# A change to a kernel

A Trainium2 kernel in raw Bass for eight cores. Each change is traced through the code before it is run; then its result is given, and at the end why.

## The inputs

From the reference program:

~~~python
kernel_name = 'mk_vit_tower_cls_d1_tok_img4096_r4_7762e8'
~~~

The reference program's inputs, by name, type and shape, before any split over the cores:

~~~text
x: float32 [32, 128, 64, 2]
cls_tok: float32 [1, 1, 1024]
L0_tok_log_dt: float32 [128, 2]
L0_tok_Lambda: float32 [64, 2]
L0_attn_wq: float32 [1024, 1024]
L0_attn_wk: float32 [256, 1024]
L0_attn_wv: float32 [256, 1024]
L0_attn_wo: float32 [1024, 1024]
L0_ffn_bases: int8 [4, 1024, 1024]
L0_ffn_alphas: float32 [4, 1024, 1]
~~~

## The kernel

This version passes the check below. Parts that the changes do not touch are left out, as marked.

~~~python
import math
from contextlib import ExitStack
import numpy as np
import concourse.bass as bass
from concourse import mybir
F32 = mybir.dt.float32
F32R = mybir.dt.float32r
BF16 = mybir.dt.bfloat16
ALU = mybir.AluOpType
ACT = mybir.ActivationFunctionType
AX = mybir.AxisListType
P = 128
NCORES = 8
BATCH = 32
NB = BATCH // NCORES
T = 128
H = T
D = 1024
NS = 64
IC = D // P
HD = 32
GROUPS = 4
KVW = 256
ROWS = NB * T
NA, NC, ND = 16, 8, 8
NBT = NC * ND
EPS_TOK = 1e-7
EPS_LN = 1e-5
TWO_PI = 2.0 * math.pi
MAGIC = 1.5 * 2.0**23
TURN = 6.283185
NEG = -1.0e30
SCALE = 1.0 / math.sqrt(HD)
K = 4
OB = P // K
NPARTS = 3
PW = 256
# ... lines 38 to 40 left out
HC = 8
STEPS = H // HC
XK = 3
QUARTER = STEPS // 4
CW = 32
def host_constants(core):
    top = np.arange(P) < NS
# ... lines 48 to 58 stand in the diff
    c["mask"] = np.where(k <= q, 0.0, NEG).astype(np.float32)
    inv = 1.0 / 10000.0 ** (np.arange(0, HD, 2, dtype=np.float32) / HD)
    f = np.arange(T + 1, dtype=np.float32)[:, None] * inv[None, :].astype(np.float32)
    emb = np.concatenate([f, f], axis=-1)[1:]
    cos, sin = np.cos(emb).T, np.sin(emb).T
# ... lines 64 to 66 left out
def need(engine, semaphore, value):
    if value > 0:
        engine.wait_ge(semaphore, value)
def quarter_columns(t, blocks, quarter):
    return t[:, blocks, :].rearrange("p i (b q h) -> p i b q h", b=NB, q=4)[:, :, :, quarter, :]
def load_rows(sp, mem, io, steps, dst, loaded):
    for k in range(XK):
        sp.wait_ge(mem["tok_stored"][k], 16 * len(range(k, steps.stop, XK)))
    first, count = steps.start % QUARTER * HC * NB, len(steps) * HC * NB
    src = io["x_tok"][steps.start * HC:steps.stop * HC].rearrange("h b n -> (h b) n")
    sp.dma_start(dst[first:first + count, :], src).then_inc(loaded, 16)
def prelude(nc, mem, io):
    CHUNKS = D // P
# ... lines 80 to 136 stand in the diff
        alpha_part = sb("alpha_part", [P, NBLK, NPARTS], BF16)
        delta = sb("p_delta", [P, OB])
        deltab = sb("p_deltab", [P, OB], BF16)
        pick = sb("pick", [P, NBLK * NPARTS, OB], BF16)
# ... lines 141 to 180 stand in the diff
        u_ready = sem("p_u_ready")
        multiplied = sem("p_multiplied")
        evicted = sem("p_evicted")
        tok_stored = mem["tok_stored"]
        rows_loaded = [sem(f"p_rows_loaded{i}") for i in range(2)]
        half_ready = sem("p_half_ready")
# ... lines 187 to 193 stand in the diff
        low_ready = sem("p_low_ready")
        block = ctx.enter_context(nc.Block())
        def tile_parts(t, half):
            i = slice(4 * half, 4 * half + 4)
# ... lines 198 to 212 stand in the diff
                    eshift[:, e0:e0 + ne].unsqueeze(1).broadcast_to([P, H, ne]))
        cut = lambda t, i, n: grid(t[:, i * HC * n:(i + 1) * HC * n], n)
        def b_product(C, Dd, i):
            return (cut(C, i, NC).unsqueeze(3).broadcast_to([P, HC, NC, ND]),
                    cut(Dd, i, ND).unsqueeze(2).broadcast_to([P, HC, NC, ND]))
        def g_product(U, A, i):
            return (cut(U, i, NB).unsqueeze(3).broadcast_to([P, HC, NB, NA]),
                    cut(A, i, NA).unsqueeze(2).broadcast_to([P, HC, NB, NA]))
        b_view = lambda t: t.rearrange("p (h c d) -> p h c d", h=HC, c=NC)
        g_view = lambda t: t.rearrange("p (h c a) -> p h c a", h=HC, c=NB)
# ... lines 223 to 232 stand in the diff
            for half in range(2):
                there, here = slice(NS * half, NS * half + NS), slice(NS * (1 - half), NS * (1 - half) + NS)
                sp.dma_start(w2[there], io["W"][here]).then_inc(w_loaded, 16)
            def store_weights(p):
                sp.wait_ge(wf_copied, 2 * p + 2)
                sp.dma_start(io["wf"][p], wfs[p % 2][:]).then_inc(wf_stored[p % 2], 16)
            store_weights(0)
            store_weights(1)
            for name in ("ident", "mask", "rope"):
# ... lines 242 to 248 stand in the diff
                    sp.wait_ge(wf_stored[q % 2], 32)
                    load_rows(sp, mem, io, steps, rows[q + 1], rows_loaded[q])
                else:
                    sp.wait_ge(turned, 2)
# ... lines 253 to 260 stand in the diff
                    n = PANEL_AFTER.index(i)
                    sp.dma_start(mem["stage"][n][:], io["panels"][n]).then_inc(mem["panel_loaded"][n], 16)
# ... lines 263 to 329 stand in the diff
                             mem["w1"][:, 0].rearrange("p i n -> p (i n)").bitcast(F32),
# ... lines 331 to 396 stand in the diff
                    for half in range(2):
                        act.wait_ge(turned, 2 * t + half + 1)
                        high, _, source = tile_parts(t, half)
                        nc.scalar.activation(high, source, ACT.Copy).then_inc(high_ready, 1)
# ... lines 401 to 406 stand in the diff
        def _(dve):
            n = [0]
            def link(ins):
                n[0] += 1
# ... lines 411 to 499 stand in the diff
                    high, low, source = tile_parts(t, half)
                    V.tensor_tensor(low, source, high.bitcast(F32), ALU.subtract).then_inc(low_ready, 1)
            for i in range(STEPS):
                if i == LOW_AFTER:
# ... lines 504 to 518 stand in the diff
                            ALU.subtract).then_inc(mem["split_low"], 1)
# ... lines 520 to 555 stand in the diff
                        wide = r.stop
                        for k in range(4):
                            c = (4 * half + k) * P
                            last = nc.tensor.transpose(pX[half][:, k * wide:(k + 1) * wide], rows[t][r, c:c + P],
                                                       mem["ident"][r, 0:wide])
                        last.then_inc(turned, 1)
UNIT = [(0, 0), (1, 0), (0, 1), (1, 1)] + [(b, kb) for b in range(2, NB) for kb in range(2)]
UNITS = len(UNIT)
KEY_PARTS = (slice(0, 2), slice(2, 4))
CLS = NB
VECTOR_SPLITS = range(F_PANEL - 1)
STATS = {"ns": "n", "ms": "m"}
# ... lines 568 to 608 left out
    last = UNITS - 1
# ... lines 610 to 618 left out
    bank, before, latest, turn = {}, {}, {}, 0
# ... lines 620 to 636 left out
def transformer(nc, mem, io):
# ... lines 638 to 650 left out
    with ExitStack() as ctx:
        sb = lambda n, s, d=F32: ctx.enter_context(nc.sbuf_tensor(n, s, d))
        sem = lambda n: ctx.enter_context(nc.semaphore(n))
# ... lines 654 to 659 left out
        xc = mem["xc"]
# ... lines 661 to 667 left out
        rstd = [sb(f"rstd{i}", [P, 1]) for i in range(2)]
        minus_half = mem["minus_half"]
        with ExitStack() as early:
            QT = early.enter_context(nc.sbuf_tensor("QT", [P, IC, ROWS], F32))
# ... lines 672 to 676 left out
        V = sb("V", [P, NB, KVW // HD, VE])
# ... lines 678 to 683 left out
        top = [sb(f"top{i}", [P, 16]) for i in range(2)]
# ... lines 685 to 691 left out
        pS = [ctx.enter_context(nc.psum_tensor(f"pS{j}", [P, 4 * T], F32)) for j in range(2)]
        pT = [ctx.enter_context(nc.psum_tensor(f"pT{j}", [P, 4 * T], F32)) for j in range(2)]
# ... lines 694 to 699 left out
        var_ready = sem("var_ready")
        rstd_ready = sem("rstd_ready")
# ... lines 702 to 862 left out
        def _(dve):
            V_ = nc.vector
            n = [0]
            def link(ins):
                n[0] += 1
                ins.then_inc(chain, 1)
                dve.wait_ge(chain, n[0])
# ... lines 870 to 907 left out
            for step in SEQ:
# ... lines 909 to 958 left out
                elif number is not None:
# ... lines 960 to 982 left out
                    else:
# ... lines 984 to 986 left out
                        V_.tensor_tensor(res, bank[0:CW, 0:width], res, ALU.add).then_inc(item_taken, 1)
        @block.tensor
        def _(pe):
# ... lines 990 to 996 left out
            X = (th, tl)
            C = (ch, cl)
            def key_part(block, quarters):
                W = (wh[place_of(K_PANEL)], wl[place_of(K_PANEL)])
# ... lines 1001 to 1004 left out
            def item(step):
# ... lines 1006 to 1010 left out
                if panel is not None:
                    pe.wait_ge(split_low, panel + 1)
                    W = (wh[place_of(panel)], wl[place_of(panel)])
# ... lines 1014 to 1057 left out
                last.then_inc(item_ready, 1)
            for step in SEQ:
# ... lines 1060 to 1065 left out
                elif kind == "sc":
# ... lines 1067 to 1075 left out
                    last.then_inc(scored, 1)
                elif kind == "t":
# ... lines 1078 to 1083 left out
                    last.then_inc(pt_ready, 1)
                elif kind == "pv":
# ... lines 1086 to 1094 left out
                    last.then_inc(pv_done, 1)
def build(nc, io):
    with ExitStack() as ctx:
        io["x_tok"] = nc.dram_tensor("x_tok", [H, NB, D], F32, kind="Internal").ap()
        io["wf"] = nc.dram_tensor("wf", [D // PW, P, IC, PW], F32, kind="Internal").ap()
        mem = {"stage": [ctx.enter_context(nc.sbuf_tensor(f"stage{i}", [P, IC * PW], F32)) for i in range(2)],
               "panel_loaded": [ctx.enter_context(nc.semaphore(f"panel_loaded{i}")) for i in range(2)]}
        for name, shape in (("xc", [P, D]), ("ident", [P, P]), ("mask", [P, T]), ("rope", [P, 2 * T]), ("minus_half", [P, 1])):
            mem[name] = ctx.enter_context(nc.sbuf_tensor(name, shape, F32))
        with ExitStack() as early:
            mem["mag"] = early.enter_context(nc.sbuf_tensor("mag", [P, 2 * IC * PW], F32))
# ... lines 1106 to 1109 left out
        mem["last_tokens"] = ctx.enter_context(nc.sbuf_tensor("last_tokens", [P, HC * NBT], F32))
        mem["xn"] = [ctx.enter_context(nc.sbuf_tensor(f"xn{i}", [P, D], F32)) for i in range(2)]
        for name in ("const_loaded", "xc_loaded", "split_high", "split_low"):
            mem[name] = ctx.enter_context(nc.semaphore(name))
        mem["tok_stored"] = [ctx.enter_context(nc.semaphore(f"tok_stored{i}")) for i in range(XK)]
        mem["rows_loaded"] = [ctx.enter_context(nc.semaphore(f"rows_loaded{i}")) for i in range(2)]
        prelude(nc, mem, io)
        transformer(nc, mem, io)
def kernel(x, cls_tok, L0_tok_log_dt, L0_tok_Lambda, L0_attn_wq, L0_attn_wk, L0_attn_wv, L0_attn_wo,
# ... lines 1119 to 1121 left out
    lay = np.ascontiguousarray
    f = lambda a: np.asarray(a)
    heads = lambda w: w.reshape(2, 4, GROUPS, HD, -1).transpose(0, 2, 1, 3, 4).reshape(D, -1)
    wq, wk, wv, wo = f(L0_attn_wq), f(L0_attn_wk), f(L0_attn_wv), f(L0_attn_wo)
# ... lines 1126 to 1128 left out
    turn = lambda a, c, axis: np.concatenate(np.split(a, [P * c], axis=axis)[::-1], axis=axis)
    cores = []
    for c in range(NCORES):
        bases = turn(turn(f(L0_ffn_bases), c, 1), c, 2)
        alphas = turn(f(L0_ffn_alphas), c, 1)
# ... lines 1134 to 1146 stand in the diff
    for name, a in cores[0].items():
        io[name] = nc.dram_tensor("in_" + name, a.shape, mybir.dt.from_np(a.dtype), kind="ExternalInput").ap()
    io["out"] = nc.dram_tensor("out_tokens", (NB, T, D), F32, kind="ExternalOutput").ap()
    io["out_cls"] = nc.dram_tensor("out_cls", (CW, P), F32, kind="ExternalOutput").ap()
# ... lines 1151 to 1157 left out
~~~

## The check

Each version is built for the chip and then run in the instruction-level simulator with its race detector on. The run must end, and the outputs must be finite and agree with the reference within bounds. A version can fail by a data race, a semaphore race, a deadlock, NaN or inf, wrong values, a read of memory that it has not written, or a refusal by the build. The simulator fills memory that was never written with NaN and refuses most reads of bytes that still belong to an earlier tile.

## Change 1, to the kernel above

~~~diff
--- before.py
+++ after.py
@@ -48,11 +48,13 @@
     c = {}
     a_first = P // NBT * core
     e = np.concatenate([np.arange(ND), ND * np.arange(NC), NBT * ((np.arange(NA) + a_first) % NA)])
-    c["exps"] = np.tile(e.astype(np.float32), (P, 1))
+    exps = np.tile(e.astype(np.float32), (P, 1))
     half_pi = math.pi / 2
-    upper = [-TURN, half_pi, -TURN, 0, -1, 1, half_pi, 1, -1]
-    lower = [TURN, 0, -TURN, half_pi, 1, -1, half_pi, -1, 1]
-    c["signs"] = np.array([upper if x else lower for x in top], np.float32)
+    root = math.sqrt(EPS_TOK) / 2
+    upper = [-TURN, half_pi, -TURN, 0, -1, 1, half_pi, 1, -1, root, EPS_LN]
+    lower = [TURN, 0, -TURN, half_pi, 1, -1, half_pi, -1, 1, root, EPS_LN]
+    signs = np.array([upper if x else lower for x in top], np.float32)
+    c["small"] = np.concatenate([exps, signs], axis=1)
     c["ident"] = np.eye(P, dtype=np.float32)
     c["delta"] = np.tile(np.eye(OB, dtype=np.float32), (K, 1))
     q, k = np.arange(T)[:, None], np.arange(T)[None, :]
@@ -80,57 +82,60 @@
     PER = P // OB
     NBASE = 4
     DEEP = 3
+    LATE = 6
     START = (0, 2 * QUARTER - 1, 3 * QUARTER - 1)
-    SQUARE, NORM, TURN_ROWS, MEAN, HIGH, RSTD = 1, 2, 4, 4, 5, 5
+    SQUARE, NORM, TURN_ROWS, HIGH, RSTD = 1, 2, 4, 5, 5
     LOW_AFTER = 9
     after = lambda i, lag: [t for t, first in enumerate(START) if min(first + lag, STEPS - 1) == i]
     before = lambda i, lag: [t for t, first in enumerate(START) if min(first + lag, STEPS) == i]
     PANEL_AFTER = (2, 6)
-    VECTOR_B2 = (3, 7, 11)
     SPLIT_AFTER = (6, 10)
+    CHUNK_AFTER = {0: LATE, 2: LATE + 1}
+    STORE_AFTER = 3
     with ExitStack() as ctx:
         sb = lambda n, s, d=F32: ctx.enter_context(nc.sbuf_tensor(n, s, d))
         sem = lambda n: ctx.enter_context(nc.semaphore(n))
+        NE = ND + NC + NA
+        NSMALL = 2 + NE + 11
         logdt = sb("logdt", [P, 2, H])
         dt = sb("dt", [P, 2, H])
-        lam = sb("lam", [P, 2])
-        NE = ND + NC + NA
-        exps = sb("p_exps", [P, NE])
+        small = sb("small", [P, NSMALL])
+        lam, exps, signs = small[:, 0:2], small[:, 2:2 + NE], small[:, 2 + NE:NSMALL]
         eshift = sb("eshift", [P, NE])
-        signs = sb("p_signs", [P, 9])
         g = sb("g", [P, 5])
+        lam2 = sb("lam2", [P, 2])
         a = sb("a", [P, 2, H])
         turns = sb("turns", [P, H])
         z = sb("z", [P, 2, 2, H])
-        SZ = {"Y": 4 * H, "D": H * ND, "C": H * NC, "A": H * NA}
-        OFF = {"Y": 0, "D": 4 * H, "C": 4 * H + H * ND, "A": 4 * H + H * (ND + NC)}
-        PH = sum(SZ.values())
-        phase = sb("phase", [P, PH])
+        SZ = {"D": H * ND, "C": H * NC, "A": H * NA}
+        OFF = {"D": 0, "C": H * ND, "A": H * (ND + NC)}
+        phase = sb("phase", [P, sum(SZ.values())])
+        phase_y = sb("phase_y", [P, 4 * H])
         mag = mem["mag"]
-        D1 = sb("D1", [P, H * ND])
+        D1a = sb("D1a", [P, H * ND])
         C1 = sb("C1", [P, H * NC])
         C2 = sb("C2", [P, H * NC])
         A1 = sb("A1", [P, H * NA])
-        D2 = phase[:, OFF["D"]:OFF["D"] + SZ["D"]]
-        A2 = phase[:, OFF["A"]:OFF["A"] + SZ["A"]]
-        em = sb("em", [P, 2, H])
         early = lambda k, first, n: mem["stage"][k][:, first:first + n]
+        two = lambda t: t.rearrange("p (r h) -> p r h", r=2)
         sin_y = early(1, 0, 4 * H)
-        tmp = [early(1, (4 + 2 * i) * H, 2 * H).rearrange("p (r h) -> p r h", r=2) for i in range(4)]
+        tanh = two(early(1, 4 * H, 2 * H))
+        half2 = two(early(1, 6 * H, 2 * H))
+        tanh2 = early(1, 8 * H, H)
+        root2 = early(1, 9 * H, H)
+        den = early(1, 10 * H, H)
+        inv = early(1, 11 * H, H)
         w1, w2 = early(1, 12 * H, H * NB), early(0, 0, H * NB)
         ut = early(0, H * NB, H * NB)
-        nd_re = sb("nd_re", [P, 2, H])
-        nd_im = sb("nd_im", [P, 2, H])
-        y = sb("y", [P, 2, H])
-        y2 = sb("y2", [P, 3, H])
-        F = sb("F", [P, 2, H])
-        FS = sb("FS", [P, 2, H])
-        U1 = sb("U1", [P, H * NB])
+        m = sb("m", [P, 2, 2, H])
+        cr = sb("cr", [P, 2, H])
+        cp = sb("cp", [P, 2, H])
         U2 = sb("U2", [P, H * NB])
         work = sb("work", [P, 4 * DEEP, HC * NBT])
         B1, B2, G, G2 = ([work[:, DEEP * k + i, :] for i in range(DEEP)] for k in range(4))
         whole = work[:].rearrange("p k n -> p (k n)")
-        xk = [mem["last_tokens"][0:NB * NA, :] if i == (STEPS - 1) % XK else sb(f"xk{i}", [NB * NA, HC * NBT])
+        PAIRS = HC // 2
+        xk = [(mem["last_tokens"] if i == (STEPS - 1) % XK else sb(f"xk{i}", [P, PAIRS * NBT]))[:, 0:PAIRS * NBT]
               for i in range(XK)]
         NBLK = D // OB
         alpha = [sb(f"alpha{i}", [P, NBLK]) for i in range(NPARTS)]
@@ -141,40 +146,57 @@
         base = [t[:].rearrange("p (b n) -> p b n", b=PER) for t in mem["base"]]
         wfs = [sb(f"wfs{i}", [P, IC, PW]) for i in range(2)]
         rows = [mem["xn"][0]] + [wfs[t % 2][:].rearrange("p i n -> p (i n)")[:, 0:D] for t in range(2)]
-        unused = mag[:, IC * PW:IC * PW + D]
+        unused = D1a
         total = sb("p_total", [P, 1])
         mean = sb("p_mean", [P, 1])
+        shift = sb("p_shift", [P, 1])
         squares = sb("p_squares", [P, 1])
         var = sb("p_var", [P, 1])
         rstd = sb("p_rstd", [P, 1])
         bias = sb("p_bias", [P, 1])
         pW = [ctx.enter_context(nc.psum_tensor(f"pW{i}", [P, IC, P], F32)) for i in range(2)]
-        pK = [ctx.enter_context(nc.psum_tensor(f"pK{i}", [P, HC * NBT], F32)) for i in range(2)]
-        pX = [ctx.enter_context(nc.psum_tensor(f"pX{i}", [P, 4 * P], F32)) for i in range(2)]
+        flat = [t[:].rearrange("p i n -> p (i n)") for t in pW]
+        pK = [flat[0][:, 512 * i:512 * i + PAIRS * NBT] for i in range(2)]
+        pX = [flat[1][:, 512 * i:512 * i + 4 * P] for i in range(2)]
+        pD = ctx.enter_context(nc.psum_tensor("pD", [P, H * ND], F32))
+        pU = ctx.enter_context(nc.psum_tensor("pU", [P, 512], F32))
+        pG = ctx.enter_context(nc.psum_tensor("pG", [P, 512], F32))
         loaded = sem("p_loaded")
         alpha_loaded = sem("p_alpha_loaded")
         w_loaded = sem("p_w_loaded")
         base_loaded = [sem(f"p_base_loaded{i}") for i in range(NBASE)]
+        parts_ready = sem("p_parts_ready")
         pick_ready = sem("p_pick_ready")
         wf_ready = sem("p_wf_ready")
         wf_copied = sem("p_wf_copied")
         wf_stored = [sem(f"p_wf_stored{i}") for i in range(2)]
+        small_ready = sem("p_small_ready")
         dt_ready = sem("p_dt_ready")
         a_ready = sem("p_a_ready")
         z_ready = sem("p_z_ready")
         tanh_ready = sem("p_tanh_ready")
+        tanh2_ready = sem("p_tanh2_ready")
         mag_ready = sem("p_mag_ready")
         turns_ready = sem("p_turns_ready")
         a_phase = sem("p_a_phase")
-        phase_ready = sem("p_phase_ready")
-        abs_ready = sem("p_abs_ready")
-        sin_ready = sem("p_sin_ready")
+        a_round = sem("p_a_round")
+        y_phase = sem("p_y_phase")
+        d_phase = sem("p_d_phase")
+        c_phase = sem("p_c_phase")
+        a_reduced = sem("p_a_reduced")
+        y_sin = sem("p_y_sin")
+        half2_ready = sem("p_half2_ready")
+        c_sin = sem("p_c_sin")
+        d_abs = sem("p_d_abs")
+        d_sin = sem("p_d_sin")
+        a_abs = sem("p_a_abs")
+        a_sin = sem("p_a_sin")
+        d1_scaled = sem("p_d1_scaled")
         scaled = sem("p_scaled")
+        a_scaled = sem("p_a_scaled")
         chain = sem("p_vector_chain")
-        pool_chain = sem("p_pool_chain")
         b1_ready = sem("p_b1_ready")
         b2_ready = sem("p_b2_ready")
-        b2_vector = sem("p_b2_vector_ready")
         g1_ready = sem("p_g1_ready")
         g2_ready = sem("p_g2_ready")
         g_ready = sem("p_g_ready")
@@ -187,7 +209,9 @@
         total_ready = sem("p_total_ready")
         mean_ready = sem("p_mean_ready")
         squares_ready = sem("p_squares_ready")
+        var_ready = sem("p_var_ready")
         rstd_ready = sem("p_rstd_ready")
+        bias_ready = sem("p_bias_ready")
         rows_ready = sem("p_rows_ready")
         turned = sem("p_turned")
         high_ready = sem("p_high_ready")
@@ -198,15 +222,16 @@
             if t == 0:
                 return mem["ch"][:, i, :], mem["cl"][:, i, :], pX[half][:, 0:4 * CW].rearrange("p (i c) -> p i c", i=4)
             return (quarter_columns(mem["th"], i, t - 1), quarter_columns(mem["tl"], i, t - 1),
-                    pX[half][:].rearrange("p (i h b) -> p i b h", i=4, b=NB))
+                    pX[half].rearrange("p (i h b) -> p i b h", i=4, b=NB))
         tile_rows = lambda t: slice(0, CW) if t == 0 else slice(0, P)
         grid = lambda v, ne: v.rearrange("p (h e) -> p h e", e=ne)
         E0 = {"D": 0, "C": ND, "A": ND + NC}
         NEXP = {"D": ND, "C": NC, "A": NA}
-        A_CUT = SZ["A"] // 4
-        part = lambda t, n: t[:, OFF[n]:OFF[n] + SZ[n]]
-        MOFF = {n: OFF[n] - SZ["Y"] for n in "DCA"}
-        mpart = lambda n: mag[:, MOFF[n]:MOFF[n] + SZ[n]]
+        part = lambda n: phase[:, OFF[n]:OFF[n] + SZ[n]]
+        mpart = lambda n: mag[:, OFF[n]:OFF[n] + SZ[n]]
+        D2, A2 = part("D"), part("A")
+        A_CUTS = 4
+        a_cut = lambda t, k: t[:, SZ["A"] // A_CUTS * k:SZ["A"] // A_CUTS * (k + 1)]
         def outer(v, n):
             e0, ne = E0[n], NEXP[n]
             return (v.unsqueeze(2).broadcast_to([P, H, ne]),
@@ -223,10 +248,6 @@
         @block.sync
         def _(sp):
             sp.dma_start(logdt[:], io["log_dt"].partition_broadcast(P)).then_inc(loaded, 16)
-            for half in range(2):
-                sp.dma_start(lam[NS * half:NS * half + NS, :], io["Lambda"]).then_inc(loaded, 16)
-            sp.dma_start(exps[:], io["exps"]).then_inc(loaded, 16)
-            sp.dma_start(signs[:], io["signs"]).then_inc(loaded, 16)
             sp.dma_start(alpha[0][:], io["alphas"]).then_inc(alpha_loaded, 16)
             sp.dma_start(delta[:], io["delta"]).then_inc(alpha_loaded, 16)
             sp.dma_start(w1[:], io["W"]).then_inc(w_loaded, 16)
@@ -242,7 +263,6 @@
                 sp.dma_start(mem[name][:], io[name]).then_inc(mem["const_loaded"], 16)
             sp.dma_start(mem["xc"][:], io["cls"].partition_broadcast(P)).then_inc(mem["xc_loaded"], 16)
             store_weights(2)
-            store_weights(3)
             def load_quarter(q):
                 steps = range(QUARTER * q, QUARTER * (q + 1))
                 if q < 2:
@@ -253,8 +273,10 @@
                     load_rows(sp, mem, io, steps if q == 2 else steps[:-1], mem["xn"][q - 2], mem["rows_loaded"][q - 2])
             for i in range(STEPS):
                 sp.wait_ge(evicted, i + 1)
-                dst = io["x_tok"][i * HC:(i + 1) * HC].rearrange("h b (a p) -> (b a) h p", p=NBT)
-                sp.dma_start(dst, xk[i % XK][:].rearrange("r (h p) -> r h p", p=NBT)).then_inc(tok_stored[i % XK], 16)
+                dst = io["x_tok"][i * HC:(i + 1) * HC].rearrange("(q r) b (a p) -> (r b a) q p", r=2, p=NBT)
+                sp.dma_start(dst, xk[i % XK].rearrange("r (q p) -> r q p", p=NBT)).then_inc(tok_stored[i % XK], 16)
+                if i == STORE_AFTER:
+                    store_weights(3)
                 if i % QUARTER == 0 and i > 0:
                     load_quarter(i // QUARTER - 1)
                 if i in PANEL_AFTER:
@@ -263,67 +285,53 @@
             load_quarter(3)
         @block.gpsimd
         def _(pool):
-            n = [0]
-            def link(ins):
-                n[0] += 1
-                ins.then_inc(pool_chain, 1)
-                pool.wait_ge(pool_chain, n[0])
             G_ = nc.gpsimd
             def load_bases(c):
                 need(pool, wf_ready, c - NBASE + 1)
                 pool.dma_start(base[c % NBASE][:], io["bases"][:, PER * c:PER * (c + 1)]).then_inc(
                     base_loaded[c % NBASE], 16)
             G_.memset(mem["minus_half"][:], -0.5).then_inc(half_ready, 1)
-            pool.wait_ge(half_ready, 1)
-            pool.wait_ge(loaded, 80)
             for c in range(NBASE):
                 load_bases(c)
-            pool.wait_ge(alpha_loaded, 32)
-            link(G_.tensor_copy(deltab[:], delta[:]))
-            for k in range(NPARTS):
-                link(G_.tensor_copy(alpha_part[:, :, k], alpha[k][:]))
-                if k + 1 < NPARTS:
-                    link(G_.tensor_tensor(alpha[k + 1][:], alpha[k][:], alpha_part[:, :, k], ALU.subtract))
+            pool.wait_ge(half_ready, 1)
             v = alpha_part[:].rearrange("p b r -> p (b r)")
             def make_pick(chunks):
                 cols = slice(NPARTS * PER * chunks.start, NPARTS * PER * chunks.stop)
                 shape = [P, cols.stop - cols.start, OB]
                 G_.tensor_tensor(pick[:, cols], deltab[:].unsqueeze(1).broadcast_to(shape),
                                  v[:, cols].unsqueeze(2).broadcast_to(shape), ALU.mult).then_inc(pick_ready, 1)
+            pool.wait_ge(parts_ready, 1)
             make_pick(range(0, 2))
+            make_pick(range(2, CHUNKS))
             pool.wait_ge(turns_ready, 1)
-            G_.tensor_tensor(grid(part(phase, "A"), NA), *outer(turns[:], "A"), ALU.mult).then_inc(a_phase, 1)
+            G_.tensor_tensor(grid(A2, NA), *outer(turns[:], "A"), ALU.mult).then_inc(a_phase, 1)
             load_bases(NBASE)
-            make_pick(range(2, CHUNKS))
+            pool.wait_ge(a_round, 1)
+            G_.tensor_tensor(A2, A2, whole[:, 0:SZ["A"]], ALU.subtract).then_inc(a_reduced, 1)
             load_bases(NBASE + 1)
             pool.wait_ge(mag_ready, 1)
-            for k, (t, name) in enumerate(((C1, "C"), (C2, "C"), (D2, "D"), (D1, "D"))):
-                pool.wait_ge(sin_ready, 2 + k)
-                G_.tensor_tensor(t[:], t[:], mpart(name), ALU.mult).then_inc(scaled, 1)
-                if k < 2:
-                    load_bases(NBASE + 2 + k)
-            pool.wait_ge(sin_ready, 6)
-            G_.tensor_tensor(A1[:, A_CUT:], A1[:, A_CUT:], mpart("A")[:, A_CUT:], ALU.mult).then_inc(scaled, 1)
-            pool.wait_ge(scaled, 5)
+            for k, t in enumerate((C1, C2)):
+                pool.wait_ge(c_sin, k + 1)
+                G_.tensor_tensor(t[:], t[:], mpart("C"), ALU.mult).then_inc(scaled, 1)
+                load_bases(NBASE + 2 + k)
+            pool.wait_ge(d_sin, 2)
+            G_.tensor_tensor(D2, D2, mpart("D"), ALU.mult).then_inc(scaled, 1)
+            for t in range(2):
+                pool.wait_ge(a_sin, t + 1)
+                G_.tensor_tensor((A1[:], A2)[t], (A1[:], A2)[t], mpart("A"), ALU.mult).then_inc(a_scaled, 1)
+            pool.wait_ge(scaled, 3)
+            pool.wait_ge(a_scaled, 2)
             pool.wait_ge(u_ready, 1)
             def norm_parts(i):
-                for t in before(i, MEAN):
-                    r = tile_rows(t)
-                    pool.wait_ge(total_ready, t + 1)
-                    G_.tensor_scalar(mean[r], total[r], -1.0 / D, None, ALU.mult).then_inc(mean_ready, 1)
                 for t in before(i, RSTD):
                     r = tile_rows(t)
-                    pool.wait_ge(squares_ready, t + 1)
-                    pool.wait_ge(mean_ready, t + 1)
-                    link(G_.tensor_scalar(var[r], squares[r], 1.0 / D, EPS_LN, ALU.mult, ALU.add))
-                    link(G_.tensor_tensor(rstd[r], var[r], mem["minus_half"][r], ALU.pow))
-                    G_.tensor_tensor(bias[r], mean[r], rstd[r], ALU.mult).then_inc(rstd_ready, 1)
+                    pool.wait_ge(var_ready, t + 1)
+                    G_.tensor_tensor(rstd[r], var[r], mem["minus_half"][r], ALU.pow).then_inc(rstd_ready, 1)
             for i in range(STEPS):
                 norm_parts(i)
                 need(pool, multiplied, i - DEEP + 1)
+                G_.tensor_tensor(b_view(B2[i % DEEP]), *b_product(C2, D2, i), ALU.mult).then_inc(b2_ready, 1)
                 G_.tensor_tensor(g_view(G2[i % DEEP]), *g_product(U2, A2, i), ALU.mult).then_inc(g2_ready, 1)
-                if i not in VECTOR_B2:
-                    G_.tensor_tensor(b_view(B2[i % DEEP]), *b_product(C2, D2, i), ALU.mult).then_inc(b2_ready, 1)
             norm_parts(STEPS)
             pool.wait_ge(mem["split_high"], 2)
             G_.tensor_tensor(mem["w1"][:, 1].rearrange("p i n -> p (i n)"), mem["stage"][1][:],
@@ -331,66 +339,87 @@
                              ALU.subtract).then_inc(mem["split_low"], 1)
         @block.scalar
         def _(act):
-            act.wait_ge(loaded, 80)
+            act.dma_start(small[:], io["small"]).then_inc(loaded, 16)
+            act.wait_ge(loaded, 32)
             nc.scalar.activation(dt[:], logdt[:], ACT.Exp).then_inc(dt_ready, 1)
             act.wait_ge(z_ready, 1)
-            nc.scalar.activation(em[:], z[:, :, 0, :], ACT.Tanh, scale=0.5).then_inc(tanh_ready, 1)
+            nc.scalar.activation(tanh, z[:, :, 0, :], ACT.Tanh, scale=0.5).then_inc(tanh_ready, 1)
             act.wait_ge(a_ready, 1)
-            for name in "DCA":
+            def magnitudes(name):
                 for e in range(NEXP[name]):
                     last = nc.scalar.activation(grid(mpart(name), NEXP[name])[:, :, e], a[:, 0, :], ACT.Exp,
                                                 scale=eshift[:, E0[name] + e:E0[name] + e + 1])
-            last.then_inc(mag_ready, 1)
+                last.then_inc(mag_ready, 1)
             def copy_weights(n):
                 p = n // 2
                 act.wait_ge(wf_ready, n + 1)
                 if n % 2 == 0:
                     need(act, wf_stored[p % 2], 16 * (p // 2))
-                nc.scalar.activation(wfs[p % 2][:, :, P * (n % 2):P * (n % 2) + P], pW[n % 2][:],
+                nc.scalar.activation(wfs[p % 2][:, :, P * (n % 2):P * (n % 2) + P], pW[min(n, LATE) % 2 if n < LATE else 1][:],
                                      ACT.Copy).then_inc(wf_copied, 1)
-            act.wait_ge(phase_ready, 1)
-            nc.scalar.activation(sin_y[:], part(phase, "Y"), ACT.Sin, scale=TURN).then_inc(sin_ready, 1)
+            act.wait_ge(tanh_ready, 1)
+            nc.scalar.activation(tanh2, tanh[:, 1], ACT.Square).then_inc(tanh2_ready, 1)
+            nc.scalar.activation(root2, tanh[:, 1], ACT.Square, scale=-math.sqrt(EPS_TOK) / 2,
+                                 bias=signs[:, 9:10]).then_inc(tanh2_ready, 1)
+            magnitudes("D")
+            magnitudes("C")
+            magnitudes("A")
+            act.wait_ge(y_phase, 1)
+            nc.scalar.activation(sin_y, phase_y[:], ACT.Sin, scale=TURN).then_inc(y_sin, 1)
+            act.wait_ge(y_sin, 1)
+            nc.scalar.activation(half2, two(sin_y[:, 2 * H:4 * H]), ACT.Square).then_inc(half2_ready, 1)
+            act.wait_ge(d_phase, 1)
+            nc.scalar.activation(D1a[:], D2, ACT.Abs).then_inc(d_abs, 1)
             copy_weights(0)
-            nc.scalar.activation(D1[:], part(phase, "D"), ACT.Abs).then_inc(abs_ready, 1)
+            act.wait_ge(c_phase, 2)
             for k, t in enumerate((C1, C2)):
                 nc.scalar.activation(t[:], t[:], ACT.Sin, scale=signs[:, 2 * k:2 * k + 1],
-                                     bias=signs[:, 2 * k + 1:2 * k + 2]).then_inc(sin_ready, 1)
+                                     bias=signs[:, 2 * k + 1:2 * k + 2]).then_inc(c_sin, 1)
+            act.wait_ge(d_abs, 1)
+            nc.scalar.activation(pD[:], D1a[:], ACT.Sin, scale=-TURN, bias=signs[:, 6:7]).then_inc(d_sin, 1)
+            nc.scalar.activation(D2, D2, ACT.Sin, scale=TURN).then_inc(d_sin, 1)
             copy_weights(1)
-            act.wait_ge(abs_ready, 1)
-            nc.scalar.activation(D2[:], part(phase, "D"), ACT.Sin, scale=TURN).then_inc(sin_ready, 1)
-            nc.scalar.activation(D1[:], D1[:], ACT.Sin, scale=-TURN, bias=signs[:, 6:7]).then_inc(sin_ready, 1)
+            act.wait_ge(a_reduced, 1)
+            nc.scalar.activation(A1[:], A2, ACT.Abs).then_inc(a_abs, 1)
+            act.wait_ge(a_abs, 1)
             copy_weights(2)
-            act.wait_ge(phase_ready, 2)
-            nc.scalar.activation(A1[:], part(phase, "A"), ACT.Abs).then_inc(abs_ready, 1)
-            act.wait_ge(abs_ready, 2)
-            nc.scalar.activation(A1[:], A1[:], ACT.Sin, scale=-TURN, bias=signs[:, 6:7]).then_inc(sin_ready, 1)
+            nc.scalar.activation(A1[:], A1[:], ACT.Sin, scale=-TURN, bias=signs[:, 6:7]).then_inc(a_sin, 1)
             copy_weights(3)
-            nc.scalar.activation(A2[:], part(phase, "A"), ACT.Sin, scale=TURN).then_inc(sin_ready, 1)
-            for n in range(4, CHUNKS):
+            nc.scalar.activation(A2, A2, ACT.Sin, scale=TURN).then_inc(a_sin, 1)
+            for n in range(4, LATE):
                 copy_weights(n)
+            n_var = [0]
             for i in range(STEPS):
                 act.wait_ge(multiplied, i + 1)
                 need(act, tok_stored[i % XK], 16 * (i // XK))
-                nc.scalar.activation(xk[i % XK][:], pK[i % 2][0:NB * NA, :], ACT.Copy).then_inc(evicted, 1)
+                nc.scalar.activation(xk[i % XK], pK[i % 2], ACT.Copy).then_inc(evicted, 1)
+                if i in CHUNK_AFTER:
+                    copy_weights(CHUNK_AFTER[i])
                 for t in after(i, 0):
                     r = tile_rows(t)
                     if t == 0:
                         act.wait_ge(mem["xc_loaded"], 16)
-                        act.wait_ge(u_ready, 1)
-                        act.wait_ge(scaled, 5)
+                        act.wait_ge(d1_scaled, 1)
                     else:
                         act.wait_ge(rows_loaded[t - 1], 16)
-                    need(act, rstd_ready, t)
+                    need(act, rows_ready, t)
                     nc.scalar.activation(unused[r], (mem["xc"] if t == 0 else rows[t])[r], ACT.Copy,
                                          accum_out=total[r]).then_inc(total_ready, 1)
+                    act.wait_ge(total_ready, t + 1)
+                    nc.scalar.activation(shift[r], total[r], ACT.Copy, scale=-1.0 / (32 * D)).then_inc(mean_ready, 1)
+                    nc.scalar.activation(mean[r], total[r], ACT.Copy, scale=-1.0 / D).then_inc(mean_ready, 1)
                 for t in after(i, SQUARE):
                     r = tile_rows(t)
-                    act.wait_ge(mean_ready, t + 1)
-                    nc.scalar.activation(unused[r], (mem["xc"] if t == 0 else rows[t])[r], ACT.Square, bias=mean[r],
-                                         accum_out=squares[r]).then_inc(squares_ready, 1)
+                    act.wait_ge(mean_ready, 2 * t + 2)
+                    nc.scalar.activation(unused[r], (mem["xc"] if t == 0 else rows[t])[r], ACT.Square, scale=1.0 / 32,
+                                         bias=shift[r], accum_out=squares[r]).then_inc(squares_ready, 1)
+                    act.wait_ge(squares_ready, t + 1)
+                    nc.scalar.activation(var[r], squares[r], ACT.Identity, bias=signs[r, 10:11]).then_inc(var_ready, 1)
                 for t in after(i, NORM):
                     r = tile_rows(t)
                     act.wait_ge(rstd_ready, t + 1)
+                    nc.scalar.activation(bias[r], mean[r], ACT.Copy, scale=rstd[r]).then_inc(bias_ready, 1)
+                    act.wait_ge(bias_ready, t + 1)
                     nc.scalar.activation(rows[t][r], (mem["xc"] if t == 0 else rows[t])[r], ACT.Identity, scale=rstd[r],
                                          bias=bias[r]).then_inc(rows_ready, 1)
                 for t in after(i, HIGH):
@@ -401,6 +430,9 @@
                 if i in SPLIT_AFTER:
                     k = SPLIT_AFTER.index(i)
                     act.wait_ge(mem["panel_loaded"][k], 16)
+                    if k == 0:
+                        act.wait_ge(scaled, 3)
+                        act.wait_ge(a_scaled, 2)
                     nc.scalar.activation(mem[f"w{k}"][:, 0].rearrange("p i n -> p (i n)"), mem["stage"][k][:],
                                          ACT.Copy).then_inc(mem["split_high"], 1)
         @block.vector
@@ -411,89 +443,101 @@
                 ins.then_inc(chain, 1)
                 dve.wait_ge(chain, n[0])
             V = nc.vector
-            dve.wait_ge(loaded, 80)
+            dve.wait_ge(loaded, 32)
+            dve.wait_ge(dt_ready, 1)
             link(V.tensor_scalar(g[:, 0:1], lam[:, 0:1], 0.0, None, ALU.is_gt))
+            for i in range(2):
+                V.tensor_scalar(a[:, i, :], dt[:, i, :], lam[:, i:i + 1], None, ALU.mult)
+            link(V.tensor_scalar(g[:, 4:5], g[:, 0:1], -2.0, 1.0, ALU.mult, ALU.add))
+            link(V.tensor_scalar(z[:, 0], a[:], g[:, 4:5], None, ALU.mult))
+            V.tensor_scalar(z[:, 1], z[:, 0], float(D), None, ALU.mult).then_inc(z_ready, 1)
             V.tensor_scalar(g[:, 1:2], g[:, 0:1], -float(ND - 1), None, ALU.mult)
             V.tensor_scalar(g[:, 2:3], g[:, 0:1], -float(ND * (NC - 1)), None, ALU.mult)
-            V.tensor_scalar(g[:, 3:4], g[:, 0:1], -float(NBT * (NA - 1)), None, ALU.mult)
-            link(V.tensor_scalar(g[:, 4:5], g[:, 0:1], -2.0, 1.0, ALU.mult, ALU.add))
+            link(V.tensor_scalar(g[:, 3:4], g[:, 0:1], -float(NBT * (NA - 1)), None, ALU.mult))
             for k, name in enumerate("DCA"):
                 e = slice(E0[name], E0[name] + NEXP[name])
                 last = V.tensor_scalar(eshift[:, e], exps[:, e], g[:, k + 1:k + 2], None, ALU.add)
-            link(last)
-            dve.wait_ge(dt_ready, 1)
-            for i in range(2):
-                last = V.tensor_scalar(a[:, i, :], dt[:, i, :], lam[:, i:i + 1], None, ALU.mult)
-            link(last)
-            V.tensor_scalar(z[:, 0], a[:], g[:, 4:5], None, ALU.mult).then_inc(a_ready, 1)
+            last.then_inc(a_ready, 1)
+            dve.wait_ge(a_ready, 1)
             V.tensor_scalar(turns[:], a[:, 1, :], 1.0 / TWO_PI, None, ALU.mult).then_inc(turns_ready, 1)
-            dve.wait_ge(turns_ready, 1)
-            dve.wait_ge(a_ready, 1)
-            V.tensor_scalar(z[:, 1], z[:, 0], float(D), None, ALU.mult).then_inc(z_ready, 1)
+            turns_p = pG[:, 0:H]
+            link(V.tensor_scalar(turns_p, a[:, 1, :], 1.0 / TWO_PI, None, ALU.mult))
+            k_d, k_y, k_c = whole[:, 2048:3072], whole[:, 3072:3584], whole[:, 3584:4608]
+            k_a = whole[:, 0:SZ["A"]]
+            link(V.tensor_tensor(grid(pD[:], ND), *outer(turns_p, "D"), ALU.mult))
+            dve.wait_ge(alpha_loaded, 32)
+            V.tensor_copy(deltab[:], delta[:])
+            for k in range(NPARTS):
+                last = V.tensor_copy(alpha_part[:, :, k], alpha[k][:])
+                if k + 1 < NPARTS:
+                    link(last)
+                    link(V.tensor_tensor(alpha[k + 1][:], alpha[k][:], alpha_part[:, :, k], ALU.subtract))
+            last.then_inc(parts_ready, 1)
+            link(V.tensor_scalar(k_d, pD[:], MAGIC, MAGIC, ALU.add, ALU.subtract))
+            V.tensor_tensor(D2, pD[:], k_d, ALU.subtract).then_inc(d_phase, 1)
             dve.wait_ge(z_ready, 1)
-            yv = part(phase, "Y").rearrange("p (s r h) -> p s r h", s=2, r=2)
+            yv = pU[:].rearrange("p (s r h) -> p s r h", s=2, r=2)
             V.tensor_scalar(yv[:, 0], z[:, :, 1, :], 1.0 / TWO_PI, None, ALU.mult)
-            V.tensor_scalar(yv[:, 1], z[:, :, 1, :], 0.5 / TWO_PI, None, ALU.mult)
-            def reduced(names):
-                lo, hi = OFF[names[0]], OFF[names[-1]] + SZ[names[-1]]
-                for name in names:
-                    if name in "DC":
-                        last = V.tensor_tensor(grid(part(phase, name), NEXP[name]), *outer(turns[:], name), ALU.mult)
-                if names == "A":
-                    dve.wait_ge(a_phase, 1)
-                else:
-                    link(last)
-                k = whole[:, 0:hi - lo]
-                link(V.tensor_scalar(k, phase[:, lo:hi], MAGIC, MAGIC, ALU.add, ALU.subtract))
-                return V.tensor_tensor(phase[:, lo:hi], phase[:, lo:hi], k, ALU.subtract)
-            link(reduced("YDC"))
+            link(V.tensor_scalar(yv[:, 1], z[:, :, 1, :], 0.5 / TWO_PI, None, ALU.mult))
+            link(V.tensor_scalar(k_y, pU[:], MAGIC, MAGIC, ALU.add, ALU.subtract))
+            V.tensor_tensor(phase_y[:], pU[:], k_y, ALU.subtract).then_inc(y_phase, 1)
+            f_c = part("C")
+            link(V.tensor_tensor(grid(f_c, NC), *outer(turns_p, "C"), ALU.mult))
+            link(V.tensor_scalar(k_c, f_c, MAGIC, MAGIC, ALU.add, ALU.subtract))
+            link(V.tensor_tensor(f_c, f_c, k_c, ALU.subtract))
             for k, t in enumerate((C1, C2)):
-                f = part(phase, "C")
-                last = V.scalar_tensor_tensor(t[:], f, signs[:, 4 + k:5 + k], f, ALU.mult, ALU.max)
-            last.then_inc(phase_ready, 1)
-            reduced("A").then_inc(phase_ready, 1)
-            dve.wait_ge(tanh_ready, 1)
-            link(V.tensor_scalar(tmp[1][:], em[:], -1.0, 1.0, ALU.mult, ALU.add))
-            link(V.reciprocal(tmp[1][:], tmp[1][:]))
-            link(V.scalar_tensor_tensor(em[:], em[:], 2.0, tmp[1][:], ALU.mult, ALU.mult))
-            yy = sin_y[:].rearrange("p (s r h) -> p s r h", s=2, r=2)
-            dve.wait_ge(sin_ready, 1)
-            V.tensor_tensor(tmp[1][:], yy[:, 1], yy[:, 1], ALU.mult)
-            link(V.tensor_scalar(tmp[2][:], em[:], 1.0, None, ALU.add))
-            V.tensor_tensor(nd_im[:], tmp[2][:], yy[:, 0], ALU.mult)
-            link(V.tensor_tensor(tmp[1][:], tmp[1][:], tmp[2][:], ALU.mult))
-            link(V.scalar_tensor_tensor(nd_re[:], tmp[1][:], -2.0, em[:], ALU.mult, ALU.add))
-            V.tensor_scalar(tmp[3][:, 0], nd_im[:, 1], lam[:, 1:2], None, ALU.mult)
-            link(V.tensor_scalar(tmp[3][:, 1], nd_im[:, 1], lam[:, 0:1], None, ALU.mult))
-            V.scalar_tensor_tensor(y[:, 0], nd_re[:, 1], lam[:, 0:1], tmp[3][:, 0], ALU.mult, ALU.subtract)
-            link(V.scalar_tensor_tensor(y[:, 1], nd_re[:, 1], lam[:, 1:2], tmp[3][:, 1], ALU.mult, ALU.add))
-            link(V.tensor_tensor(y2[:, 0:2], y[:], y[:], ALU.mult))
-            link(V.scalar_tensor_tensor(y2[:, 2], y2[:, 0], EPS_TOK, y2[:, 1], ALU.add, ALU.add))
-            link(V.reciprocal(y2[:, 2], y2[:, 2]))
-            V.tensor_tensor(tmp[0][:, 0], nd_re[:, 0], y[:, 0], ALU.mult)
-            V.tensor_tensor(tmp[0][:, 1], nd_im[:, 0], y[:, 0], ALU.mult)
-            V.tensor_tensor(em[:, 0], nd_im[:, 0], y[:, 1], ALU.mult)
-            link(V.tensor_tensor(em[:, 1], nd_re[:, 0], y[:, 1], ALU.mult))
-            V.tensor_tensor(tmp[1][:, 0], tmp[0][:, 0], em[:, 0], ALU.add)
-            link(V.tensor_tensor(tmp[1][:, 1], tmp[0][:, 1], em[:, 1], ALU.subtract))
-            link(V.tensor_tensor(F[:], tmp[1][:], y2[:, 2:3].broadcast_to([P, 2, H]), ALU.mult))
-            V.tensor_scalar(FS[:, 0], F[:, 0], signs[:, 7:8], None, ALU.mult)
-            link(V.tensor_scalar(FS[:, 1], F[:, 1], signs[:, 8:9], None, ALU.mult))
+                V.scalar_tensor_tensor(t[:], f_c, signs[:, 4 + k:5 + k], f_c, ALU.mult, ALU.max).then_inc(c_phase, 1)
+            dve.wait_ge(a_phase, 1)
+            V.tensor_scalar(k_a, A2, MAGIC, MAGIC, ALU.add, ALU.subtract).then_inc(a_round, 1)
+            ps = two(pU[:, 0:2 * H])
+            qs = two(pU[:, 2 * H:4 * H])
+            ws, xs = two(pG[:, 0:2 * H]), two(pG[:, 2 * H:4 * H])
+            dve.wait_ge(tanh2_ready, 2)
+            V.tensor_tensor(lam2[:, 0:1], lam[:, 0:1], lam[:, 0:1], ALU.mult)
+            link(V.tensor_tensor(lam2[:, 1:2], lam[:, 1:2], lam[:, 1:2], ALU.mult))
+            V.tensor_tensor(lam2[:, 0:1], lam2[:, 0:1], lam2[:, 1:2], ALU.add)
+            V.tensor_scalar(ps, tanh, 1.0, None, ALU.add)
+            link(V.tensor_scalar(qs, tanh, -1.0, 1.0, ALU.mult, ALU.add))
+            dve.wait_ge(half2_ready, 1)
+            link(V.tensor_tensor(ws, half2, ps, ALU.mult))
+            sv = two(sin_y[:, 0:2 * H])
+            V.scalar_tensor_tensor(m[:, 1], ps, 0.5, sv, ALU.mult, ALU.mult)
+            link(V.tensor_tensor(m[:, 0], tanh, ws, ALU.subtract))
+            V.tensor_scalar(xs[:, 0], m[:, 1, 1], lam[:, 1:2], None, ALU.mult)
+            link(V.tensor_scalar(xs[:, 1], m[:, 1, 1], lam[:, 0:1], None, ALU.mult))
+            vs = ws
+            V.scalar_tensor_tensor(vs[:, 0], m[:, 0, 1], lam[:, 0:1], xs[:, 0], ALU.mult, ALU.subtract)
+            V.scalar_tensor_tensor(vs[:, 1], m[:, 0, 1], lam[:, 1:2], xs[:, 1], ALU.mult, ALU.add)
+            u_den = ps[:, 1]
+            link(V.tensor_scalar(u_den, tanh2, -1.0, 1.0, ALU.mult, ALU.add))
+            link(V.tensor_tensor(u_den, half2[:, 1], u_den, ALU.mult))
+            link(V.tensor_tensor(u_den, u_den, tanh2, ALU.add))
+            link(V.scalar_tensor_tensor(den, u_den, lam2[:, 0:1], root2, ALU.mult, ALU.add))
+            link(V.tensor_tensor(ps[:, 0], den, qs[:, 0], ALU.mult))
+            link(V.reciprocal(inv, ps[:, 0]))
+            V.tensor_tensor(qs[:, 1], inv, qs[:, 1], ALU.mult)
+            V.tensor_tensor(xs, m[:, :, 0], vs[:, 0:1].broadcast_to([P, 2, H]), ALU.mult)
+            link(V.tensor_tensor(cr[:], m[:, :, 0], vs[:, 1:2].broadcast_to([P, 2, H]), ALU.mult))
+            V.tensor_tensor(cp[:, 0], xs[:, 0], cr[:, 1], ALU.add)
+            link(V.tensor_tensor(cp[:, 1], xs[:, 1], cr[:, 0], ALU.subtract))
+            F = ws
+            link(V.tensor_tensor(F, cp[:], qs[:, 1:2].broadcast_to([P, 2, H]), ALU.mult))
             per_image = lambda t: t.unsqueeze(2).broadcast_to([P, H, NB])
-            wv = lambda t: grid(t[:], NB)
+            wv = lambda t: grid(t, NB)
             dve.wait_ge(w_loaded, 48)
-            V.tensor_tensor(wv(U1), wv(w1), per_image(FS[:, 0]), ALU.mult)
-            V.tensor_tensor(wv(U2), wv(w1), per_image(FS[:, 1]), ALU.mult)
+            V.scalar_tensor_tensor(wv(pU[:]), per_image(F[:, 1]), signs[:, 8:9], wv(w1), ALU.mult, ALU.mult)
+            link(V.tensor_tensor(wv(ut), wv(w2), per_image(F[:, 0]), ALU.mult))
+            link(V.tensor_tensor(U2[:], pU[:], ut, ALU.subtract))
+            V.scalar_tensor_tensor(wv(pU[:]), per_image(F[:, 0]), signs[:, 7:8], wv(w1), ALU.mult, ALU.mult)
             link(V.tensor_tensor(wv(ut), wv(w2), per_image(F[:, 1]), ALU.mult))
-            link(V.tensor_tensor(U1[:], U1[:], ut[:], ALU.subtract))
-            link(V.tensor_tensor(wv(ut), wv(w2), per_image(F[:, 0]), ALU.mult))
-            link(V.tensor_tensor(U2[:], U2[:], ut[:], ALU.subtract))
-            dve.wait_ge(mag_ready, 1)
-            dve.wait_ge(sin_ready, 7)
-            V.tensor_tensor(A2[:], A2[:], mpart("A"), ALU.mult)
-            V.tensor_tensor(A1[:, :A_CUT], A1[:, :A_CUT], mpart("A")[:, :A_CUT], ALU.mult).then_inc(u_ready, 1)
+            V.tensor_tensor(pU[:], pU[:], ut, ALU.subtract).then_inc(u_ready, 1)
+            dve.wait_ge(mag_ready, 3)
+            dve.wait_ge(d_sin, 1)
+            V.tensor_tensor(pD[:], pD[:], mpart("D"), ALU.mult).then_inc(d1_scaled, 1)
             dve.wait_ge(u_ready, 1)
-            dve.wait_ge(scaled, 5)
+            dve.wait_ge(d1_scaled, 1)
+            dve.wait_ge(scaled, 3)
+            dve.wait_ge(a_scaled, 1)
             def low_parts(t):
                 for half in range(2):
                     dve.wait_ge(high_ready, 2 * t + half + 1)
@@ -504,15 +548,14 @@
                     low_parts(0)
                 u = i % DEEP
                 need(dve, multiplied, i - DEEP + 1)
-                V.tensor_tensor(b_view(B1[u]), *b_product(C1, D1, i), ALU.mult).then_inc(b1_ready, 1)
-                if i in VECTOR_B2:
-                    V.tensor_tensor(b_view(B2[u]), *b_product(C2, D2, i), ALU.mult).then_inc(b2_vector, 1)
-                V.tensor_tensor(g_view(G[u]), *g_product(U1, A1, i), ALU.mult).then_inc(g1_ready, 1)
+                need(dve, g_ready, i)
+                V.tensor_tensor(g_view(pG[:]), *g_product(pU[:], A1, i), ALU.mult).then_inc(g1_ready, 1)
+                V.tensor_tensor(b_view(B1[u]), *b_product(C1, pD, i), ALU.mult).then_inc(b1_ready, 1)
                 dve.wait_ge(g1_ready, i + 1)
                 dve.wait_ge(g2_ready, i + 1)
-                V.tensor_tensor(G[u], G[u], G2[u], ALU.add).then_inc(g_ready, 1)
+                V.tensor_tensor(G[u], pG[:], G2[u], ALU.add).then_inc(g_ready, 1)
             low_parts(1)
-            dve.wait_ge(squares_ready, len(START))
+            dve.wait_ge(var_ready, len(START))
             dve.wait_ge(mem["split_high"], 1)
             V.tensor_tensor(mem["w0"][:, 1].rearrange("p i n -> p (i n)"), mem["stage"][0][:],
                             mem["w0"][:, 0].rearrange("p i n -> p (i n)").bitcast(F32),
@@ -520,36 +563,42 @@
             low_parts(2)
         @block.tensor
         def _(pe):
-            for n in range(CHUNKS):
+            def weights(n):
                 pe.wait_ge(pick_ready, 1 if n < 2 else 2)
                 pe.wait_ge(base_loaded[n % NBASE], 16 * (n // NBASE + 1))
-                need(pe, wf_copied, n - 1)
+                need(pe, wf_copied, n - 1 if n < LATE else n)
                 for b in range(PER):
                     for i in range(IC):
                         for k in range(NPARTS):
-                            last = nc.tensor.matmul(pW[n % 2][:, i, OB * b:OB * (b + 1)],
+                            last = nc.tensor.matmul(pW[n % 2 if n < LATE else 1][:, i, OB * b:OB * (b + 1)],
                                                     base[n % NBASE][:, b, P * i:P * (i + 1)],
                                                     pick[:, NPARTS * (PER * n + b) + k, :],
                                                     start=(k == 0), stop=(k == NPARTS - 1))
                 last.then_inc(wf_ready, 1)
+            for n in range(LATE):
+                weights(n)
             pe.wait_ge(mem["const_loaded"], 48)
+            pe.wait_ge(wf_copied, LATE - 1)
             for i in range(STEPS):
                 u = i % DEEP
                 pe.wait_ge(b1_ready, i + 1)
-                by_vector = len([k for k in VECTOR_B2 if k <= i])
-                need(pe, b2_ready, i + 1 - by_vector)
-                need(pe, b2_vector, by_vector)
+                pe.wait_ge(b2_ready, i + 1)
                 pe.wait_ge(g_ready, i + 1)
                 need(pe, evicted, i - 1)
-                for h in range(HC):
-                    cols = slice(h * NBT, (h + 1) * NBT)
+                for q in range(PAIRS):
                     for k, b in enumerate((B1, B2)):
-                        last = nc.tensor.matmul(pK[i % 2][0:NB * NA, cols],
-                                                G[u][:, h * NB * NA:(h + 1) * NB * NA], b[u][:, cols],
-                                                start=(k == 0), stop=(k == 1))
+                        for r in range(2):
+                            h = 2 * q + r
+                            last = nc.tensor.matmul(pK[i % 2][64 * r:64 * r + NB * NA, q * NBT:(q + 1) * NBT],
+                                                    G[u][:, h * NB * NA:(h + 1) * NB * NA],
+                                                    b[u][:, h * NBT:(h + 1) * NBT], start=(k == 0), stop=(k == 1))
                 last.then_inc(multiplied, 1)
+                if i in CHUNK_AFTER:
+                    weights(CHUNK_AFTER[i])
                 for t in after(i, TURN_ROWS):
                     pe.wait_ge(rows_ready, t + 1)
+                    if t == 0:
+                        pe.wait_ge(wf_copied, CHUNKS)
                     for half in range(2):
                         need(pe, low_ready, 2 * (t - 1) + half + 1)
                         r = tile_rows(t)
@@ -1134,13 +1183,13 @@
         arrays = {
             "W": lay(f(x)[NB * c:NB * (c + 1)].transpose(3, 2, 1, 0)).reshape(P, H * NB),
             "log_dt": lay(f(L0_tok_log_dt).T),
-            "Lambda": lay(f(L0_tok_Lambda)),
             "cls": lay(turn(f(cls_tok).reshape(D), c, 0)),
             "panels": lay(np.concatenate([panels(turn(wqkv, c, 0)), panels(turn(wot, c, 1))])),
             "bases": lay(bases.reshape(K, D // OB, OB, D).transpose(0, 2, 1, 3)).reshape(P, D // OB, D),
             "alphas": lay(alphas.reshape(K, D // OB, OB).transpose(0, 2, 1)).reshape(P, D // OB),
         }
         arrays.update(host_constants(c))
+        arrays["small"] = lay(np.concatenate([np.tile(f(L0_tok_Lambda), (2, 1)), arrays["small"]], axis=1))
         cores.append(arrays)
     nc = bacc.Bacc("TRN2", target_bir_lowering=False, num_devices=NCORES)
     io = {}
~~~

### Trace

1. Hunks in order.
 - Host constants: `exps` and `signs` merge into `small`, with two new sign columns.
 - Step constants: `LATE = 6`, `CHUNK_AFTER`, `STORE_AFTER`; `MEAN` and `VECTOR_B2` go.
 - Buffers: `small`, `phase_y`, `D1a`, `m`, `cr`, `cp`; `xk` becomes [128, 256]; `unused` moves to `D1a`.
 - PSUM: `pK` and `pX` become views of `pW[0]` and `pW[1]`; `pD`, `pU`, `pG` are new.
 - Semaphores: phase and sin counters split.
 - SP: small loads go, `store_weights(3)` moves to step 3, new token store pattern.
 - Pool: parts and mean work go; B2 on every step.
 - ACT: loads `small`, reordered tables, late chunk copies, statistics.
 - DVE: new discretisation algebra; G product into `pG`.
 - PE: six chunks before the loop, two inside, matmuls in pairs.

2. PSUM space. `pW` is 2 × 8·128·4 B = 8 KiB, `pD` 128·8·4 = 4 KiB, `pU` and `pG` 2 KiB each: 16 KiB, exactly eight banks. SBUF shrinks: `U1`, `y`, `y2`, `nd_*`, `F`, `FS`, `em` go, and the two private `xk` lose 1 KiB each. Fits.

3. Does `small` match its slices? Lambda tiled gives [128,2], then 32 + 11 columns: 45 = `NSMALL`. `logdt` adds 16 and `small` 16 to `loaded`; readers wait for 32, the full total, so an intermediate count cannot satisfy them. Pool drops its wait, but its `eshift` read is behind `turns_ready`, issued after DVE's `dve.wait_ge(a_ready, 1)`. Closed.

4. `pW` against `pK`. Chunks 0..5 alternate, so `pW[0]` holds 0, 2, 4. PE runs `pe.wait_ge(wf_copied, LATE - 1)`, i.e. 5, so copy 4 is finished before `pK` is written. Chunk 5 may still be in `pW[1]`; chunk 6 also goes there and needs `wf_copied` 6. Chunk 7 needs 7. The copy reads `pW[1]` for n ≥ 6. Transposes into `pX` at step 4 wait `wf_copied` 8. Halves of `pX` and the two `pK` are each a separate bank, so an ACT read of one bank leaves the other to PE; `need(pe, evicted, i - 1)` protects reuse.

5. Do late chunks deadlock? PE after step 0: weights(6), base slot 2, load 6 needs `wf_ready` 3; load 7 needs 4, hence weights(3), hence copy 1. On ACT copy 0 precedes the C sines and copy 1 follows the D sines, neither needing Pool's C products. Copy 2 waits `a_reduced`; Pool reaches that after load 4 (`wf_ready` 1). ACT copies 6 after eviction 0 and 7 after eviction 2. Copy 4 needs store 0 (`wf_copied` 2), copy 6 needs store 1 (4). SP store 2 waits 6, store 3 at step 3 waits 8. `load_quarter(0)` at step 4 needs `wf_stored[0]` 32: stores 0 and 2. All met.

6. Norm schedule. ACT waits `rstd_ready` 1 at step 2; Pool supplies it before step 5, whose predecessor needs only `multiplied` 2. Tile 1: ACT at step 9 against Pool before step 12 (step 11 needs `multiplied` 9, already reached). Tile 2: ACT at step 13 against `norm_parts(STEPS)`, with step 15 needing 13. No cycle. Variance: (x/32 − total/(32·1024))² summed equals the mean square, since 32² = D; EPS enters by column 10.

7. Pair matmuls. Outputs start at partitions 0 and 64, 64 rows each, so `start` touches different quadrants; the Trainium skill's PSUM page states that groups in different quadrants of one bank are independent. A later q's `start` clears only bits of finished columns. The store maps partition 64r+16b+a to h = 2q+r, b, and column 64a+p; strides 4096, 1024, 64 merge. Correct mapping.

8. Are two PSUM inputs given to any VectorE instruction? That page says the second would read as zeros. `ws`: `half2` SBUF, `ps` PSUM. `vs`: `m` SBUF, `xs` PSUM. `xs`, `cr`: `m` SBUF. `cp`: `xs` PSUM, `cr` SBUF. `F`: `cp` SBUF. U lines: `w1`, `w2`, `ut` SBUF. `ps[:, 0]`: `den` SBUF. G: `pU` with `A1`, then `pG` with `G2`; B1: `C1` with `pD`. One each. Pool touches none: it reads `turns`, not `turns_p`, and `U2`, which is SBUF.

9. Algebra. With t = tanh(z/2) and s² the half-angle square, numerator m = (t − s²(1+t), ½(1+t)sin), scaled by 2/(1−t). |m|² expands to t² + s²(1−t²), matching `u_den`. The ε term becomes ε(1−t₁)²/4, matching `root2`. F = m₀·conj(v)·q₁/(q₀·den), as in `qs[:, 1]`. Signs 7 and 8 reach U1 and U2 as earlier.

10. DVE read-after-write. The skill says the DVE drain does not make such a read safe. `cr` is linked after unlinked `qs[:,1]` and `xs`; `lam2` is linked before the sum and before use; `eshift` is closed by `a_ready`; `pU` by `u_ready`. `vs` lines are followed by several links before `xs` is rewritten. Covered.

11. `whole` reuse: `k_a` covers 0:2048, B1 and the first B2 slot. Pool reads it before `a_reduced`; DVE writes B1 after `a_scaled` 1, later on Pool. `k_d`, `k_y`, `k_c` are DVE-only, ahead of `u_ready`. `pD`: ACT's sine follows `d_phase`; DVE's scaling follows `d_sin` 1; no overlap in those banks.

12. Pool waits only `mag_ready` 1 before the C and A products. Could it read magnitudes unwritten? `c_sin` is incremented after all three `magnitudes` calls on ACT, and ScalarE is strict FIFO, so it closes. `split_high` into the w0 storage also waits `scaled` 3 and `a_scaled` 2; `d1_scaled` was awaited at step 0. Whether the storage behind `mag` is reused stands in left-out lines. `last_tokens` is wide enough for its 256-column view.

13. Operand legality: `ACT.Copy` with `scale=rstd[r]` is a per-partition pointer scale, which the skill allows for ACTIVATE. No fault remains. The riskiest new access is PE's first write to `pK` over `pW[0]`, closed by `pe.wait_ge(wf_copied, LATE - 1)`. The forecast is a pass.

Verdict before the run: it passes the check (chance of passing: 77 in 100).

### Result

The version passed the check. It also gave the right result on a Trainium2 chip.

## Why change 1 passed

A near version failed with a data race:

~~~text
PsumBankConflict: PSUM bank conflict (core 0): PE WRITE(pW1) and the earlier Activation READ(pW1) both use PSUM bank 2, partitions 0-31, and nothing orders them: the earlier instruction is Activation instruction #53 and engine PE is only synchronized with Activation instructions through #52.
Prior Instruction I-286 : ACT Activation wait:S[p_wf_ready]>=6 out=[dt.float32@wfs0_set+128:[[2048, 128], [256, 8], [1, 128]]] in=[dt.float32@pW1_set:[[1024, 128], [1, 1024]], 0, 1, 0] func=ActivationFunctionType.Copy  update:S[p_wf_copied]++1
[cut]
~~~

From that version to this one:

~~~diff
--- before.py
+++ after.py
@@ -567,5 +567,5 @@
                 pe.wait_ge(pick_ready, 1 if n < 2 else 2)
                 pe.wait_ge(base_loaded[n % NBASE], 16 * (n // NBASE + 1))
-                need(pe, wf_copied, n - 1 if n <= LATE else n)
+                need(pe, wf_copied, n - 1 if n < LATE else n)
                 for b in range(PER):
                     for i in range(IC):
~~~

The near version broke at the switch from alternating PSUM buffers to one buffer. Chunks 0 to 5 use `pW[n % 2]`, so chunk 5 sits in `pW[1]`. Chunk 6 goes to `pW[1]` too, directly behind chunk 5. A lag of one copy (`n - 1`) is enough while the buffers alternate, but not here.

With `need(pe, wf_copied, n - 1 if n < LATE else n)` chunk 6 waits for 6, that is for copies 0 to 5. The near version's `n <= LATE` made it wait for 5, which leaves copy 5 open.

The message names that pair: the PE write to `pW1` against Activation #53, a copy that waits on `p_wf_ready` 6 and writes `wfs0` from element 128, hence chunk 5. PE was synchronized only through #52, which fits the count of 5. The earlier `pe.wait_ge(wf_copied, LATE - 1)` also gives only 5.

The code's counts decide. The Trainium skill's PSUM page adds that two engines on one bank and quadrant at once raise a collision error, a TensorE write against a ScalarE read included. The near version on a chip: not run.

The trace in hindsight. The forecast was right. Step 4 decided it: it saw that chunk 5 may still be in `pW[1]` and that chunk 6 "needs `wf_copied` 6", which is the wait the near version lacked. Step 13 named another place as riskiest, PE's first write to `pK` over `pW[0]`; that wait for 5 is also needed, but it does not cover copy 5. Step 12 left the storage behind `mag` to left-out lines; the pass settles this doubt for the simulator's checks, and the chip gave the right result.

To carry over. When a loop stops alternating between two PSUM buffers and stays on one, recount the wait for the first iteration on the single buffer: it must cover the copy of the iteration directly before it if that iteration used the same buffer.
